# Attention stage: score/exp look-ahead, depth of the exponential buffer, and interleaving of row-max work on the tensor engine

A Trainium2 kernel in raw Bass, reviewed for correctness before it was run.

## The reference

~~~python
import numpy as np
import jax
import jax.numpy as jnp
def _softmax(x, axis=-1):
    return jax.nn.softmax(x, axis=axis)
def _gelu(x):
    return jax.nn.gelu(x, approximate=True)
def _silu(x):
    return jax.nn.silu(x)
def _sigmoid(x):
    return jax.nn.sigmoid(x)
def _layernorm(x, axis=-1, eps=1e-05):
    m = jnp.mean(x, axis=axis, keepdims=True)
    v = jnp.var(x, axis=axis, keepdims=True)
    return (x - m) / jnp.sqrt(v + eps)
def _scatter_add(tgt, idx, src, axis=0):
    return tgt.at[idx].add(src)
def _segment_sum(src, seg, n):
    return jax.ops.segment_sum(src, seg, n)
kernel_name = 'mk_seq_postln_d1_jaxref_r4_d491ce'
def setup_inputs(seed: int=0):
    np.random.seed(seed)
    _w = jnp.asarray
    def _L0_attn_setup():
        import jax, jax.numpy as jnp
        import numpy as np
        from math import sqrt
        D, H, B, L = (256, 16, 2, 512)
        DK = D // H
        def linear(x, w, b):
            return x @ w.T + b
        def conv1d(x, w, b, padding, groups=1):
            y = jax.lax.conv_general_dilated(x, w, window_strides=(1,), padding=(padding,), dimension_numbers=('NCH', 'OIH', 'NCH'), feature_group_count=groups)
            return y + b[None, :, None]
        key = jax.random.key(seed)
        ks = jax.random.split(key, 26)
        def n(k, shape, s=0.02):
            return jax.random.normal(k, shape, jnp.float32) * s
        return {'x': jax.random.normal(ks[0], (B, L, D), jnp.float32), 'Wq_w': n(ks[1], (D, D)), 'Wq_b': n(ks[2], (D,)), 'Wk_w': n(ks[3], (D, D)), 'Wk_b': n(ks[4], (D,)), 'Wv_w': n(ks[5], (D, D)), 'Wv_b': n(ks[6], (D,)), 'convq_w': n(ks[7], (D, D, 3)), 'convq_b': n(ks[8], (D,)), 'convk_w': n(ks[9], (D, D, 3)), 'convk_b': n(ks[10], (D,)), 'qproj_w': n(ks[11], (D, 2 * D)), 'qproj_b': n(ks[12], (D,)), 'kproj_w': n(ks[13], (D, 2 * D)), 'kproj_b': n(ks[14], (D,)), 'tau1_w': n(ks[15], (2 * D, 1, 3)), 'tau1_b': n(ks[16], (2 * D,)), 'tau2_w': n(ks[17], (H, 2 * D, 1)), 'tau2_b': n(ks[18], (H,)), 'del1_w': n(ks[19], (2 * D, 1, 3)), 'del1_b': n(ks[20], (2 * D,)), 'del2_w': n(ks[21], (H, 2 * D, 1)), 'del2_b': n(ks[22], (H,)), 'out_w': n(ks[23], (D, D)), 'out_b': n(ks[24], (D,))}
    _L0_attn_in = _L0_attn_setup()
    def _L0_ffn_setup():
        import jax, jax.numpy as jnp
        import numpy as np
        BLOCK = 32
        BETA = 4.0
        RANGE_SCALE = 0.5
        FP4_MAX = 6.0
        TINY = 1e-30
        def _fp4_round(a):
            e = jnp.clip(jnp.floor(jnp.log2(jnp.maximum(a, TINY))), 0.0, 2.0)
            step = jnp.exp2(e - 1.0)
            return jnp.round(a / step) * step
        def mxfp4_pseudo_quant(x, delta, block_size=BLOCK, beta=BETA, range_scale=RANGE_SCALE):
            shp = x.shape
            xb = x.reshape(-1, block_size)
            amax = jnp.max(jnp.abs(xb), axis=-1, keepdims=True)
            e = jnp.floor(jnp.log2(jnp.maximum(amax, TINY)))
            scale = jnp.where(amax > 0, jnp.exp2(e - 2.0), 1.0)
            d = range_scale * jnp.tanh(beta * delta)
            scale = scale * jnp.exp2(d)
            xs = xb / scale
            q = jnp.sign(xs) * _fp4_round(jnp.clip(jnp.abs(xs), 0.0, FP4_MAX))
            y = scale * (xs + jax.lax.stop_gradient(q - xs))
            return y.reshape(shp)
        key = jax.random.key(seed)
        ks = jax.random.split(key, 5)
        B, S, D_IN, D_OUT = (4, 2048, 256, 256)
        x = jax.random.normal(ks[0], (B, S, D_IN), dtype=jnp.float32)
        weight = jax.random.normal(ks[1], (D_OUT, D_IN), dtype=jnp.float32) * 0.02
        bias = jax.random.normal(ks[2], (D_OUT,), dtype=jnp.float32) * 0.02
        delta_w = jax.random.normal(ks[3], (D_OUT, D_IN // BLOCK), dtype=jnp.float32) * 0.01
        delta_act = jax.random.normal(ks[4], (1,), dtype=jnp.float32) * 0.01
        return {'x': x, 'weight': weight, 'bias': bias, 'delta_w': delta_w, 'delta_act': delta_act}
    _L0_ffn_in = _L0_ffn_setup()
    _d = {'L0_attn_x': _L0_attn_in['x'], 'L0_attn_Wq_w': _L0_attn_in['Wq_w'], 'L0_attn_Wq_b': _L0_attn_in['Wq_b'], 'L0_attn_Wk_w': _L0_attn_in['Wk_w'], 'L0_attn_Wk_b': _L0_attn_in['Wk_b'], 'L0_attn_Wv_w': _L0_attn_in['Wv_w'], 'L0_attn_Wv_b': _L0_attn_in['Wv_b'], 'L0_attn_convq_w': _L0_attn_in['convq_w'], 'L0_attn_convq_b': _L0_attn_in['convq_b'], 'L0_attn_convk_w': _L0_attn_in['convk_w'], 'L0_attn_convk_b': _L0_attn_in['convk_b'], 'L0_attn_qproj_w': _L0_attn_in['qproj_w'], 'L0_attn_qproj_b': _L0_attn_in['qproj_b'], 'L0_attn_kproj_w': _L0_attn_in['kproj_w'], 'L0_attn_kproj_b': _L0_attn_in['kproj_b'], 'L0_attn_tau1_w': _L0_attn_in['tau1_w'], 'L0_attn_tau1_b': _L0_attn_in['tau1_b'], 'L0_attn_tau2_w': _L0_attn_in['tau2_w'], 'L0_attn_tau2_b': _L0_attn_in['tau2_b'], 'L0_attn_del1_w': _L0_attn_in['del1_w'], 'L0_attn_del1_b': _L0_attn_in['del1_b'], 'L0_attn_del2_w': _L0_attn_in['del2_w'], 'L0_attn_del2_b': _L0_attn_in['del2_b'], 'L0_attn_out_w': _L0_attn_in['out_w'], 'L0_attn_out_b': _L0_attn_in['out_b'], 'L0_ffn_weight': _L0_ffn_in['weight'], 'L0_ffn_bias': _L0_ffn_in['bias'], 'L0_ffn_delta_w': _L0_ffn_in['delta_w'], 'L0_ffn_delta_act': _L0_ffn_in['delta_act']}
    _x0 = _d['L0_attn_x']
    _d['L0_attn_x'] = jax.random.normal(jax.random.fold_in(jax.random.key(seed), 1), (2, 2048, 256), dtype=_x0.dtype)
    del _x0
    return _d
def reference(L0_attn_x, L0_attn_Wq_w, L0_attn_Wq_b, L0_attn_Wk_w, L0_attn_Wk_b, L0_attn_Wv_w, L0_attn_Wv_b, L0_attn_convq_w, L0_attn_convq_b, L0_attn_convk_w, L0_attn_convk_b, L0_attn_qproj_w, L0_attn_qproj_b, L0_attn_kproj_w, L0_attn_kproj_b, L0_attn_tau1_w, L0_attn_tau1_b, L0_attn_tau2_w, L0_attn_tau2_b, L0_attn_del1_w, L0_attn_del1_b, L0_attn_del2_w, L0_attn_del2_b, L0_attn_out_w, L0_attn_out_b, L0_ffn_weight, L0_ffn_bias, L0_ffn_delta_w, L0_ffn_delta_act):
    def _L0_attn_ref(x, Wq_w, Wq_b, Wk_w, Wk_b, Wv_w, Wv_b, convq_w, convq_b, convk_w, convk_b, qproj_w, qproj_b, kproj_w, kproj_b, tau1_w, tau1_b, tau2_w, tau2_b, del1_w, del1_b, del2_w, del2_b, out_w, out_b):
        import jax, jax.numpy as jnp
        import numpy as np
        from math import sqrt
        D, H, B, L = (256, 16, 2, 512)
        DK = D // H
        def linear(x, w, b):
            return x @ w.T + b
        def conv1d(x, w, b, padding, groups=1):
            y = jax.lax.conv_general_dilated(x, w, window_strides=(1,), padding=(padding,), dimension_numbers=('NCH', 'OIH', 'NCH'), feature_group_count=groups)
            return y + b[None, :, None]
        b_, l_, _ = x.shape
        q_in = linear(x, Wq_w, Wq_b).transpose(0, 2, 1)
        Q3 = conv1d(q_in, convq_w, convq_b, (1, 1))
        Q_cat = jnp.concatenate([q_in, Q3], axis=1).transpose(0, 2, 1)
        Q = linear(Q_cat, qproj_w, qproj_b).reshape(b_, l_, H, DK).transpose(0, 2, 1, 3)
        k_in = linear(x, Wk_w, Wk_b).transpose(0, 2, 1)
        K3 = conv1d(k_in, convk_w, convk_b, (1, 1))
        K_cat = jnp.concatenate([k_in, K3], axis=1).transpose(0, 2, 1)
        K = linear(K_cat, kproj_w, kproj_b).reshape(b_, l_, H, DK).transpose(0, 2, 1, 3)
        V = linear(x, Wv_w, Wv_b).reshape(b_, l_, H, DK).transpose(0, 2, 1, 3)
        x_conv = x.transpose(0, 2, 1)
        tau = jax.nn.sigmoid(conv1d(jax.nn.gelu(conv1d(x_conv, tau1_w, tau1_b, (1, 1), groups=D), approximate=False), tau2_w, tau2_b, (0, 0)))
        delta = jax.nn.sigmoid(conv1d(jax.nn.gelu(conv1d(x_conv, del1_w, del1_b, (1, 1), groups=D), approximate=False), del2_w, del2_b, (0, 0)))
        scores = jnp.einsum('bhqd,bhkd->bhqk', Q, K) / sqrt(DK)
        scores = scores * tau[..., None] + delta[:, :, None, :]
        attn = jax.nn.softmax(scores, axis=-1)
        out = jnp.einsum('bhqk,bhkd->bhqd', attn, V)
        out = out.transpose(0, 2, 1, 3).reshape(b_, l_, D)
        return linear(out, out_w, out_b)
    def _L0_ffn_ref(x, weight, bias, delta_w, delta_act):
        import jax, jax.numpy as jnp
        import numpy as np
        BLOCK = 32
        BETA = 4.0
        RANGE_SCALE = 0.5
        FP4_MAX = 6.0
        TINY = 1e-30
        def _fp4_round(a):
            e = jnp.clip(jnp.floor(jnp.log2(jnp.maximum(a, TINY))), 0.0, 2.0)
            step = jnp.exp2(e - 1.0)
            return jnp.round(a / step) * step
        def mxfp4_pseudo_quant(x, delta, block_size=BLOCK, beta=BETA, range_scale=RANGE_SCALE):
            shp = x.shape
            xb = x.reshape(-1, block_size)
            amax = jnp.max(jnp.abs(xb), axis=-1, keepdims=True)
            e = jnp.floor(jnp.log2(jnp.maximum(amax, TINY)))
            scale = jnp.where(amax > 0, jnp.exp2(e - 2.0), 1.0)
            d = range_scale * jnp.tanh(beta * delta)
            scale = scale * jnp.exp2(d)
            xs = xb / scale
            q = jnp.sign(xs) * _fp4_round(jnp.clip(jnp.abs(xs), 0.0, FP4_MAX))
            y = scale * (xs + jax.lax.stop_gradient(q - xs))
            return y.reshape(shp)
        x_q = mxfp4_pseudo_quant(x, delta_act)
        w_q = mxfp4_pseudo_quant(weight, delta_w.reshape(-1, 1))
        return jnp.einsum('bsd,od->bso', x_q, w_q) + bias
    x = L0_attn_x
    x = _layernorm(x + _L0_attn_ref(x, L0_attn_Wq_w, L0_attn_Wq_b, L0_attn_Wk_w, L0_attn_Wk_b, L0_attn_Wv_w, L0_attn_Wv_b, L0_attn_convq_w, L0_attn_convq_b, L0_attn_convk_w, L0_attn_convk_b, L0_attn_qproj_w, L0_attn_qproj_b, L0_attn_kproj_w, L0_attn_kproj_b, L0_attn_tau1_w, L0_attn_tau1_b, L0_attn_tau2_w, L0_attn_tau2_b, L0_attn_del1_w, L0_attn_del1_b, L0_attn_del2_w, L0_attn_del2_b, L0_attn_out_w, L0_attn_out_b), axis=-1)
    x = _layernorm(x + _L0_ffn_ref(x, L0_ffn_weight, L0_ffn_bias, L0_ffn_delta_w, L0_ffn_delta_act), axis=-1)
    return x
_drawn_inputs = setup_inputs
def setup_inputs(seed=0):
    import zlib
    import numpy as np
    out = dict(_drawn_inputs(seed))
    spreads = {}
    factors = {'L0_attn_Wq_w': 8.0,
     'L0_attn_Wq_b': 8.0,
     'L0_attn_Wk_w': 8.0,
     'L0_attn_Wk_b': 64.0,
     'L0_attn_Wv_w': 8.0,
     'L0_attn_Wv_b': 4.495,
     'L0_attn_convq_w': 8.0,
     'L0_attn_convq_b': 8.0,
     'L0_attn_convk_w': 8.0,
     'L0_attn_convk_b': 200.0,
     'L0_attn_qproj_w': 8.0,
     'L0_attn_qproj_b': 8.0,
     'L0_attn_kproj_w': 8.0,
     'L0_attn_kproj_b': 200.0,
     'L0_attn_tau1_w': 25.328,
     'L0_attn_tau1_b': 32.247,
     'L0_attn_tau2_w': 22.442,
     'L0_attn_tau2_b': 63.369,
     'L0_attn_del1_w': 47.131,
     'L0_attn_del1_b': 64.0,
     'L0_attn_del2_w': 46.813,
     'L0_attn_del2_b': 200.0,
     'L0_attn_out_w': 4.512,
     'L0_ffn_bias': 2.919,
     'L0_ffn_delta_w': 3.943,
     'L0_attn_out_b': 5.136}
    for name, (base, spread) in spreads.items():
        noise = np.random.default_rng([zlib.crc32(name.encode()), seed]).standard_normal(out[name].shape)
        drawn = base * np.exp(spread * noise) if base else spread * noise
        out[name] = jnp.asarray(drawn.astype(out[name].dtype))
    for name, factor in factors.items():
        out[name] = (out[name] * factor).astype(out[name].dtype)
    return out
~~~

## The kernel before

This version passed the check below.

Parts that the change does not touch are left out, as marked.

~~~python
from contextlib import ExitStack
import concourse.bass as bass
from concourse import mybir
F32 = mybir.dt.float32
BF16 = mybir.dt.bfloat16
I32 = mybir.dt.int32
ALU = mybir.AluOpType
ACT = mybir.ActivationFunctionType
AX = mybir.AxisListType
P = 128
NB, L, D = 2, 2048, 256
H, DK = 16, 16
CT = D // P
TAPS = 3
LP = L + TAPS - 1
CH = 512
NQ = L // CH
NCHUNK = NB * NQ
TT = CH // P
HG = 4
NG = NB * H // HG
NIT = NG * NQ
KT = L // P
TERMS = 6
ROW_AUG = TERMS * DK
ROW_MAX = ROW_AUG + 3
K_S = ROW_MAX
K_ST = ROW_MAX + 3
Q_PARTS = (0, 0, 0, 1, 1, 2)
K_PARTS = (0, 1, 2, 0, 1, 0)
VW = DK + 1
BLOCK = 32
NBLK = D // BLOCK
EPS = 1e-5
TINY = 1e-30
LN2 = 0.6931471805599453
EXPONENT = 0x7F800000
GROUP_DMAS = 2 * TERMS + 1
# ... lines 39 to 46 left out
def quantise(nc, link, v, x, n, work, scratch, small, factor):
# ... lines 48 to 53 left out
    if factor.shape[-1] == 1:
        link(nc.vector.tensor_scalar(sc, p2, 0.25, factor, ALU.mult, ALU.mult))
    else:
        link(nc.vector.scalar_tensor_tensor(sc, p2, 0.25, factor, ALU.mult, ALU.mult))
    link(nc.vector.reciprocal(rs, sc))
    link(nc.vector.tensor_tensor(blocks(work), blocks(x), wide(rs), ALU.mult))
    link(nc.vector.tensor_scalar(work, work, 6.0, -6.0, ALU.min, ALU.max))
    link(nc.vector.tensor_scalar(scratch.bitcast(I32), work.bitcast(I32), EXPONENT, None, ALU.bitwise_and))
    link(nc.vector.tensor_scalar(scratch, scratch, 1.0, 0.75 * 2.0**23, ALU.max, ALU.mult))
# ... lines 63 to 65 left out
def layer_kernel(nc, t, out):
    dram = lambda name, shape, dt: nc.dram_tensor(name, shape, dt, kind="Internal").ap()
# ... lines 68 to 73 left out
    with ExitStack() as top:
        def sb(ctx, name, shape, dt=F32):
            return ctx.enter_context(nc.sbuf_tensor(name, shape, dt))
        def sem(name):
            return top.enter_context(nc.semaphore(name))
        ps = top.enter_context(nc.psum_tensor("ps", [P, 8, CH], F32))
        k_set = sb(top, "k_set", [P, 2 * HG * L], BF16)
        q_set = sb(top, "q_set", [P, 2 * HG * L], BF16)
        v_all = sb(top, "v_all", [P, NB * KT, H, VW])
        ident_b = sb(top, "ident_b", [P, P], BF16)
        ident_f = sb(top, "ident_f", [P, P])
# ... lines 85 to 95 left out
        def group_load(eng, b, h0, off, done):
            for dst, src, parts in ((k_set, k_parts, K_PARTS), (q_set, q_parts, Q_PARTS)):
                for r, part in enumerate(parts):
                    eng.dma_start(
                        dst[DK * r:DK * (r + 1), bass.ds(off, HG * L)].rearrange("d (h l) -> d h l", h=HG),
# ... lines 101 to 117 left out
        N_X, N_DW = CT + 2, 8
        with ExitStack() as s1:
# ... lines 120 to 130 left out
            N_W = 3
            with nc.Block() as block:
                @block.sync
                def _(sp):
                    for s, side in enumerate("qk"):
                        sp.dma_start(conv[:, s], t[f"conv{side}"].rearrange("(a p) t c -> p a t c", p=P)).then_inc(w_loaded[s], 16)
                        sp.dma_start(proj[:, s], t[f"proj{side}"].rearrange("(a p) o -> p a o", p=P)).then_inc(w_loaded[s], 16)
# ... lines 138 to 150 left out
                def _(act):
                    act.dma_start(fd[:], t["ffn_dw"].rearrange("(a p) k -> p a k", p=P)).then_inc(fd_loaded, 16)
                    act.dma_start(da[:], t["ffn_da"].partition_broadcast(P)).then_inc(fd_loaded, 16)
                    for k, name in enumerate(("tau", "del")):
                        act.dma_start(dw_w[:, k], t[f"{name}1w"].rearrange("(a p) r t -> p a r t", p=P)).then_inc(dw_loaded, 16)
                        act.dma_start(dw_b[:, k], t[f"{name}1b"].rearrange("(a p) r -> p a r", p=P)).then_inc(dw_loaded, 16)
# ... lines 157 to 165 left out
                def _(pool):
# ... lines 167 to 169 left out
                    pool.wait_ge(ident_ready, 3)
                    for n, ones in enumerate((k_set[ROW_AUG:P, :], q_set[ROW_AUG:P, :], v_all[:, :, :, DK:VW])):
                        nc.gpsimd.memset(ones, 1.0).then_inc(ones_set, 1)
                        pool.wait_ge(ones_set, n + 1)
# ... lines 174 to 177 left out
                def _(pe):
# ... lines 179 to 195 left out
                    for s in range(2):
                        for o in range(CT):
# ... lines 198 to 200 left out
                            pairs += [(proj[:, s, CT + m, cols], b_conv[:, s, m:m + 1]) for m in range(CT)]
                            for k, group in enumerate((pairs, pairs[:CT], pairs[2 * CT:3 * CT])):
                                for n, (w, v) in enumerate(group):
                                    last = nc.tensor.matmul(column(k), w, v, start=(n == 0), stop=(n == len(group) - 1))
                    last.then_inc(beta_full, 1)
                @block.vector
                def _(dve):
# ... lines 208 to 210 left out
                    for s in range(2):
                        for t_ in range(TAPS):
                            dve.wait_ge(d_full, TAPS * s + t_ + 1)
                            for c in range(CT):
                                src = ps[:, 3 * s + t_, D * c:D * (c + 1)]
                                if t_ == 1:
                                    nc.vector.tensor_tensor(d_t[:, s, c, t_, :], src, proj[:, s, c, :], ALU.add).then_inc(d_out, 1)
                                else:
                                    nc.vector.tensor_copy(d_t[:, s, c, t_, :], src).then_inc(d_out, 1)
                    for s in range(2):
# ... lines 221 to 233 left out
        with ExitStack() as s2:
# ... lines 235 to 262 left out
            dve2 = sem("dve2")
            edges = lambda q: [(0, slice(1 if q == 0 else 0, CH - 1 if q == NQ - 1 else CH))] + \
                ([(1, slice(0, 1))] if q == 0 else []) + ([(2, slice(CH - 1, CH))] if q == NQ - 1 else [])
            COMBOS = [(k, c, r) for c in range(CT) for r in range(2) for k in range(2)]
            DVE2 = 8 + (2 * CT + 1) * 3
            with nc.Block() as block:
# ... lines 269 to 309 left out
                def _(act):
# ... lines 311 to 315 left out
                    with act.Fori(0, NB, 1) as b:
                        for q in range(NQ):
# ... lines 318 to 322 left out
                            for o in range(CT):
# ... lines 324 to 328 left out
                                last.then_inc(k_evac, 1)
                            for j, (k, c, r) in enumerate(COMBOS):
                                act.wait_ge(conv_done, 8 * n + j + 1)
                                y = hid[:, k, c, r]
# ... lines 333 to 340 left out
                    pool.wait_ge(x_loaded, 16 * N_X)
                    pool.wait_ge(x1_loaded, 16 * CT)
                    with pool.Fori(0, NCHUNK, 1) as n:
                        pool.wait_ge(v_full, 2 * n + 2)
                        nc.gpsimd.tensor_copy(x_v[:], x_t[:, :, bass.ds(n // NQ, 1), bass.ds((n % NQ) * CH + 1, CH)]
                                              .rearrange("p c b l -> p c (b l)")).then_inc(x_ready, 1)
                @block.vector
                def _(dve):
                    dve.sem_inc(q_evac, CT)
                    dve.sem_inc(k_split, CT)
                    dve.sem_inc(v_evac, 2)
                    dve.sem_inc(d_split, 1)
                    dve.wait_ge(dw_loaded, 16 * N_DW)
                    dve.wait_ge(x_loaded, 16 * N_X)
                    dve.wait_ge(x1_loaded, 16 * CT)
                    def split(link, x, parts, done):
                        left = rem[x.start_partition():x.start_partition() + x.shape[0]]
                        link(nc.vector.tensor_copy(parts[:, 0], x))
                        link(nc.vector.tensor_tensor(left, x, parts[:, 0], ALU.subtract))
                        link(nc.vector.tensor_copy(parts[:, 1], left))
                        nc.vector.tensor_tensor(parts[:, 2], left, parts[:, 1], ALU.subtract).then_inc(done, 1)
                    with dve.Fori(0, NB, 1) as b:
                        for q in range(NQ):
                            n = b * NQ + q
                            link = chain(dve, dve2, n * DVE2)
                            for tap in (0, 2):
                                for j, (k, c, r) in enumerate(COMBOS):
                                    y = hid[:, k, c, r]
                                    if tap == 0:
                                        dve.wait_ge(mid_ready, 8 * n + j + 1)
                                    else:
                                        dve.wait_ge(dve2, n * DVE2 + j + 1)
                                    ins = nc.vector.scalar_tensor_tensor(
                                        y, x_t[:, c, bass.ds(b, 1), q * CH + tap:q * CH + tap + CH].rearrange("p b l -> p (b l)"),
                                        dw_w[:, k, c, r, tap:tap + 1], y, ALU.mult, ALU.add)
                                    ins.then_inc(dve2 if tap == 0 else conv_done, 1)
                            link.count[0] = 8
                            for o in range(CT):
                                dve.wait_ge(k_evac, CT * n + o + 1 + CT)
                                dve.wait_ge(k_stored[o], 16 * n + 16)
                                split(link, kx[:, o], k_sp[:, o], k_split)
                            for v in range(2):
                                dve.wait_ge(v_full, 2 * n + v + 3)
                                nc.vector.tensor_tensor(
                                    v_all[:, bass.ds(n * TT + 2 * v, 2), :, 0:DK], ps[:, 4 + v, :].rearrange("p (a h d) -> p a h d", a=2, h=H),
                                    bv_bc[:].rearrange("p (h d) -> p h d", h=H).unsqueeze(1).broadcast_to([P, 2, H, DK]), ALU.add).then_inc(v_evac, 1)
                            dve.wait_ge(td_ready, n + 2)
                            dve.wait_ge(d_stored, 16 * n + 16)
                            split(link, td[32:32 + H], d_sp[32:32 + H], d_split)
                            for o in range(CT):
                                dve.wait_ge(q_full, CT * n + o + 1)
                                dve.wait_ge(tau_loaded, 32 * n + 32)
                                for which, cols in edges(q):
                                    last = nc.vector.scalar_tensor_tensor(qx[:, o, cols], ps[:, 2 + o, cols], side_bias[:, 0, o, which:which + 1],
                                                                          tau_r[:, o, cols], ALU.add, ALU.mult)
                                last.then_inc(q_evac, 1)
                            for o in range(CT):
                                dve.wait_ge(q_evac, CT * n + o + 1 + CT)
                                dve.wait_ge(q_stored[o], 16 * n + 16)
                                split(link, qx[:, o], q_sp[:, o], q_split)
                            assert link.count[0] == DVE2
                @block.tensor
                def _(pe):
                    pe.sem_inc(td_full, 1)
                    pe.sem_inc(v_full, 2)
                    pe.wait_ge(x_loaded, 16 * N_X)
                    pe.wait_ge(x1_loaded, 16 * CT)
                    pe.wait_ge(dw_loaded, 16 * N_DW)
                    with pe.Fori(0, NB, 1) as b:
                        for q in range(NQ):
                            n = b * NQ + q
                            x = lambda c, lo: x_t[:, c, bass.ds(b, 1), lo:lo + CH].rearrange("p b l -> p (b l)")
                            def project(side, bank, o, done):
                                for m in range(TAPS * CT):
                                    c, tap = m // TAPS, m % TAPS
                                    last = nc.tensor.matmul(ps[:, bank, :], m_t[:, side, c, tap, P * o:P * (o + 1)], x(c, q * CH + tap),
                                                            start=(m == 0), stop=(m == TAPS * CT - 1))
                                last.then_inc(done, 1)
                            for o in range(CT):
                                pe.wait_ge(k_evac, CT * n + o + 1)
                                project(1, o, o, k_full)
                            for v in range(2):
                                pe.wait_ge(x_ready, n + 1)
                                pe.wait_ge(v_evac, 2 * n + v + 1)
                                for a in range(2):
                                    for c in range(CT):
                                        last = nc.tensor.matmul(ps[:, 4 + v, D * a:D * (a + 1)], x_v[:, c, (2 * v + a) * P:(2 * v + a + 1) * P],
                                                                wv_t[:, c, :], start=(c == 0), stop=(c == CT - 1))
                                last.then_inc(v_full, 1)
                            pe.wait_ge(td_ready, n + 1)
                            for j, (k, c, r) in enumerate(COMBOS):
                                pe.wait_ge(gelu_done, 8 * n + j + 1)
                                last = nc.tensor.matmul(ps[32 * k:32 * k + H, 6, :], pw_w[:, k, 2 * c + r, :], hid[:, k, c, r, :],
                                                        start=(j < 2), stop=(j >= 6))
                            last.then_inc(td_full, 1)
                            for o in range(CT):
                                pe.wait_ge(q_evac, CT * n + o + 1)
                                project(0, 2 + o, o, q_full)
        early.close()
        with ExitStack() as s3:
            E_BUFS = 4
            v_grp = sb(s3, "v_grp", [P, KT, HG, 32])
            e = sb(s3, "e", [P, E_BUFS, HG * CH])
            ev = sb(s3, "ev", [P, CH])
            mx = sb(s3, "mx", [P, HG * TT, NQ])
            nm = sb(s3, "nm", [P, HG * TT])
            nm_rem = sb(s3, "nm_rem", [P, 2, HG * TT])
            nm_pad = sb(s3, "nm_pad", [P, P], BF16)
            nm_parts = nm_pad[:, 0:3 * HG * TT].rearrange("p (h t q) -> p h t q", h=HG, t=3)
            nm_rows = sb(s3, "nm_rows", [3 * HG * TT, P], BF16)
            st_full = sem("st_full")
            e_ready = sem("e_ready")
            pv_done = sem("pv_done")
            v_ready = sem("v_ready")
            v_zero = sem("v_zero")
            att_evac = sem("att_evac")
            att_stored = sem("att_stored")
            s_full = sem("s_full")
            s_free = sem("s_free")
            nm_ready = sem("nm_ready")
            rows_set = sem("rows_set")
            dve3 = sem("dve3")
            NM_LINKS = 4
            ROWS_INC = 16 * HG
            UNITS = HG * TT * NQ
            LEAD = 24
            DEFER = 6
            ROWS_AT = 13
            bank = lambda slot: 5 + slot % 3
            class Segment:
                def __init__(self, items, base, first=False):
                    self.items, self.base, self.first = items, base, first
                def wait_bank(self, pe, s):
                    if s >= 3:
                        pe.wait_ge(s_free, self.base + (s - 2))
                    elif s < 2 and not self.first:
                        pe.wait_ge(s_free, self.base - (1 - s))
                def wait_item(self, dve, s):
                    dve.wait_ge(s_full, self.base + (s + 1))
            def with_rows(units, j):
                at = 1 + max(n for n, u in enumerate(units) if u[0] == j)
                at = min(at + DEFER, len(units))
                return units[:at] + [(j, "rows")] + units[at:]
            lead_in = Segment(with_rows([(0, u) for u in range(UNITS)] + [(1, u) for u in range(LEAD)], 0), 0, first=True)
            steady = with_rows([(1, u) for u in range(LEAD, UNITS)] + [(2, u) for u in range(LEAD)], 1)
            ending = with_rows([(1, u) for u in range(LEAD, UNITS)], 1)
            assert len(lead_in.items) % 3 == 2 and len(steady) % 3 == 2
            segment = lambda i, items: Segment(items, i * len(steady) + len(lead_in.items))
            def offsets(j):
                keys = (j // NQ) % 2 * (HG * L)
                return keys, keys + (j % NQ) * CH
            def pe_item(pe, seg, s, i, where):
                j, u = seg.items[s]
                if u == "rows":
                    pe.wait_ge(nm_ready, i + j + 1)
                    seg.wait_bank(pe, s)
                    nc.tensor.transpose(ps[:, bank(s), 0:P // 2].bitcast(BF16), nm_pad[:], ident_b[:]).then_inc(s_full, 1)
                else:
                    h, qt, kc = u // (TT * NQ), u // NQ % TT, u % NQ
                    keys, queries = where[j]
                    seg.wait_bank(pe, s)
                    nc.tensor.matmul(ps[:, bank(s), :], q_set[0:K_S, bass.ds(queries + (h * L + qt * P), P)],
                                     k_set[0:K_S, bass.ds(keys + (h * L + kc * CH), CH)], start=True, stop=True).then_inc(s_full, 1)
            def dve_items(dve, seg, i):
                parts = lambda t_: nm_parts[:, :, t_]
                cols = lambda x: x.rearrange("p (h q) -> p h q", h=HG)
                todo = []
                def negated(n):
                    if n == 0:
                        link(nc.vector.tensor_reduce(nm[:], mx[:], AX.X, ALU.max, negate=True))
                    else:
                        dve.wait_ge(dve3, chain_base + n)
                        src, part = (nm[:] if n < 3 else nm_rem[:, 0]), (n - 1) // 2
                        if n % 2:
                            nc.vector.tensor_copy(parts(part), cols(src)).then_inc(dve3, 1)
                        elif n == 2:
                            nc.vector.tensor_tensor(cols(nm_rem[:, 0]), cols(src), parts(0), ALU.subtract).then_inc(dve3, 1)
                        else:
                            nc.vector.tensor_tensor(parts(2), cols(src), parts(1), ALU.subtract).then_inc(nm_ready, 1)
                last_unit = max(n for n, (j, u) in enumerate(seg.items) if u == UNITS - 1)
                for s, (j, u) in enumerate(seg.items):
                    if u == "rows":
                        for n in todo:
                            negated(n)
                        todo = []
                        seg.wait_item(dve, s)
                        dve.wait_ge(rows_set, (i + j + 1) * ROWS_INC)
                        nc.vector.tensor_copy(nm_rows[:], ps[0:3 * HG * TT, bank(s), 0:P // 2].bitcast(BF16)).then_inc(s_free, 1)
                        continue
                    seg.wait_item(dve, s)
                    nc.vector.reduce_max(mx[:, u // NQ, u % NQ:u % NQ + 1], ps[:, bank(s), :], AX.X).then_inc(s_free, 1)
                    if s == last_unit:
                        dve.wait_ge(s_free, seg.base + (s + 1))
                        chain_base = (i + j) * NM_LINKS
                        link = chain(dve, dve3, chain_base)
                        negated(0)
                        todo = [1, 2, 3, 4]
                    elif todo:
                        negated(todo.pop(0))
            def act_rows(act, j, seg):
                act.wait_ge(s_free, seg.base + (next(s for s, item in enumerate(seg.items) if item[1] == "rows") + 1))
                _, queries = offsets(j)
                for h in range(HG):
                    act.dma_start(q_set[ROW_MAX:ROW_MAX + 3, bass.ds(queries + h * L, CH)].rearrange("t (a l) -> t a l", a=TT),
                                  nm_rows[h * 3 * TT:(h + 1) * 3 * TT, :]).then_inc(rows_set, 16)
            with nc.Block() as block:
                @block.tensor
                def _(pe):
                    pe.sem_inc(pv_done, E_BUFS)
                    for s in range(len(lead_in.items)):
                        pe_item(pe, lead_in, s, 0, {0: (0, 0), 1: (0, CH)})
                    def st(i, kt, pair, where):
                        keys, queries = where
                        pe.wait_ge(e_ready, 2 * KT * i + (2 * kt + pair + 1))
                        for h in (2 * pair, 2 * pair + 1):
                            last = nc.tensor.matmul(ps[:, h, :], k_set[0:K_ST, bass.ds(keys + (h * L + kt * P), P)],
                                                    q_set[0:K_ST, bass.ds(queries + h * L, CH)], start=True, stop=True)
                        last.then_inc(st_full, 1)
                    def pv(i, kt):
                        if kt == 0:
                            pe.wait_ge(att_evac, i + 1)
                        if kt % 4 == 0:
                            pe.wait_ge(v_ready, 4 * i + (kt // 4 + 1))
                        pe.wait_ge(e_ready, 2 * KT * i + (2 * kt + 4))
                        for h in range(HG):
                            last = nc.tensor.matmul(ps[32 * h:32 * (h + 1), 4, :], v_grp[:, kt, h, :], e[:, kt % E_BUFS, h * CH:(h + 1) * CH],
                                                    start=(kt == 0), stop=(kt == KT - 1))
                        last.then_inc(pv_done, 1)
                    def iteration(i, items, more):
                        seg = segment(i, items) if items else None
                        fixed = isinstance(i, int)
                        where = {j: offsets(i + j) if fixed else tuple(pe.snap(r) for r in offsets(i + j))
                                 for j in ((0, 1, 2) if more and len(items) == len(steady) else (0, 1) if more else (0,))}
                        if len(items) == len(steady):
                            pe.wait_ge(group_loaded, (i + 2) // NQ * (16 * GROUP_DMAS) + 16 * GROUP_DMAS)
                        spots = KT * 2 if len(items) == len(steady) else KT * 3 // 2
                        issued = 0
                        for d in range(KT // 2):
                            for n, (kt, pair) in enumerate((2 * d + 2 + n // 2, n % 2) for n in range(4)):
                                if kt < KT:
                                    st(i, kt, pair, where[0])
                                elif more:
                                    if kt == KT and pair == 0:
                                        pe.wait_ge(rows_set, ROWS_INC * (i + 3))
                                    st(i + 1, kt - KT, pair, where[1])
                                upto = min(len(items) * (4 * d + n + 1) // spots, len(items))
                                for s in range(issued, upto):
                                    pe_item(pe, seg, s, i, where)
                                issued = upto
                            pv(i, 2 * d)
                            pv(i, 2 * d + 1)
                    pe.wait_ge(rows_set, ROWS_INC * 2)
                    for kt in range(2):
                        for pair in range(2):
                            st(0, kt, pair, offsets(0))
                    with pe.Fori(0, NIT - 2, 1) as i:
                        iteration(i, steady, True)
                    iteration(NIT - 2, ending, True)
                    iteration(NIT - 1, [], False)
                @block.scalar
                def _(act):
                    act.sem_inc(e_ready, 2)
                    act.sem_inc(att_evac, 1)
                    act.sem_inc(rows_set, ROWS_INC)
                    act_rows(act, 0, lead_in)
                    def exps(i, kt):
                        for pair in range(2):
                            act.wait_ge(st_full, 2 * KT * i + (2 * kt + pair + 1))
                            if pair == 0:
                                act.wait_ge(pv_done, KT * i + (kt + 1))
                            nc.scalar.activation(e[:, kt % E_BUFS, 2 * pair * CH:2 * (pair + 1) * CH],
                                                 ps[:, 2 * pair:2 * pair + 2, :].rearrange("p a q -> p (a q)"), ACT.Exp).then_inc(e_ready, 1)
                    def iteration(i, items):
                        seg = segment(i, items)
                        for kt in range(2, KT):
                            exps(i, kt)
                            if kt == ROWS_AT and items:
                                act_rows(act, i + 1, seg)
                        if items:
                            for kt in range(2):
                                exps(i + 1, kt)
                        act.wait_ge(pv_done, KT * i + (KT + E_BUFS))
                        act.wait_ge(att_stored, 16 * i + 16)
                        nc.scalar.activation(ev[:], ps[:, 4, :], ACT.Copy).then_inc(att_evac, 1)
                    for kt in range(2):
                        exps(0, kt)
                    with act.Fori(0, NIT - 2, 1) as i:
                        iteration(i, steady)
                    iteration(NIT - 2, ending)
                    iteration(NIT - 1, [])
                    act.wait_ge(rows_set, ROWS_INC * (NIT + 1))
                @block.vector
                def _(dve):
                    nc.vector.memset(nm_pad[:], 0.0)
                    dve_items(dve, lead_in, 0)
                    with dve.Fori(0, NIT - 2, 1) as i:
                        dve_items(dve, segment(i, steady), i)
                    dve_items(dve, segment(NIT - 2, ending), NIT - 2)
                @block.gpsimd
                def _(pool):
                    def refill(i, c):
                        g = i // NQ
                        nc.gpsimd.tensor_copy(
                            v_grp[:, 4 * c:4 * (c + 1), :, 0:VW],
                            v_all[:, bass.ds(g // 4 * KT + 4 * c, 4), bass.ds(g % 4 * HG, HG), :]).then_inc(v_ready, 1)
                    nc.gpsimd.memset(v_grp[:], 0.0).then_inc(v_zero, 1)
                    pool.wait_ge(v_zero, 1)
                    for c in range(4):
                        refill(0, c)
                    with pool.Fori(0, NIT - 1, 1) as i:
                        for c in range(4):
                            pool.wait_ge(pv_done, KT * i + (4 * c + 4 + E_BUFS))
                            refill(i + 1, c)
                @block.sync
                def _(sp):
                    sp.sem_inc(att_stored, 16)
                    def store(i):
                        sp.wait_ge(att_evac, i + 2)
                        sp.dma_start(att[bass.ds(i, 1)].rearrange("i p q -> (i p) q"), ev[:]).then_inc(att_stored, 16)
                    def four(g):
                        for q in range(NQ):
                            store(g * NQ + q)
                    four(0)
                    with sp.Fori(1, NG - 1, 1) as g:
                        sp.wait_ge(st_full, g * (2 * KT * NQ))
                        group_load(sp, (g + 1) // 4, (g + 1) % 4 * HG, (g + 1) % 2 * (HG * L), group_loaded)
                        four(g)
                    four(NG - 1)
                    sp.wait_ge(att_stored, 16 * (NIT + 1))
                    sp.wait_ge(group_loaded, 16 * GROUP_DMAS * NG)
        with ExitStack() as s4:
            z = sb(s4, "z", [P, CH])
            rz = sb(s4, "rz", [P, CH])
            a_t = sb(s4, "a_t", [P, 2, CT, CH])
            r_t = sb(s4, "r_t", [P, 2, CT, CH])
            x_in = sb(s4, "x_in", [P, 2, TT, D])
            y1 = sb(s4, "y1", [P, TT, D])
            yb = sb(s4, "yb", [P, TT, D])
            work = sb(s4, "work", [P, TT, D])
            scr = sb(s4, "scr", [P, TT, D])
            xq = sb(s4, "xq", [P, TT, D])
            xq_t = sb(s4, "xq_t", [P, TT, CT, P])
            o_sb = sb(s4, "o_sb", [P, 2, TT, D])
            stats = [sb(s4, f"stats{k}", [P, TT, 6]) for k in range(2)]
            mv = [sb(s4, f"mv{k}", [P, TT, 2]) for k in range(2)]
            std = [sb(s4, f"std{k}", [P, TT]) for k in range(2)]
            rstd = [sb(s4, f"rstd{k}", [P, TT]) for k in range(2)]
            shift = [sb(s4, f"shift{k}", [P, TT]) for k in range(2)]
            small = [sb(s4, f"small{n}", [P, TT * NBLK]) for n in range(3)]
            z_loaded, z_ready, z_stored = sem("z_loaded"), sem("z_ready"), sem("z_stored")
            fq_ready, ft_full, fw_ready = sem("fq_ready"), sem("ft_full"), sem("fw_ready")
            a_loaded = [sem(f"a_loaded{n}") for n in range(2)]
            x_in_loaded = [sem(f"x_in_loaded{n}") for n in range(2)]
            x_biased = sem("x_biased")
            a_norm = sem("a_norm")
            o_full = sem("o_full")
            mean = [sem(f"mean{k}") for k in range(2)]
            root = [sem(f"root{k}") for k in range(2)]
            affine = [sem(f"affine{k}") for k in range(2)]
            y_ready = sem("y_ready")
            y_biased = sem("y_biased")
            xq_ready = sem("xq_ready")
            t_full, t_evac = sem("t_full"), sem("t_evac")
            f_full = sem("f_full")
            out_ready = sem("out_ready")
            out_stored = [sem(f"out_stored{n}") for n in range(2)]
            chain_norm = [sem(f"chain_norm{k}") for k in range(2)]
            chain_quant, chain_w = sem("chain_quant"), sem("chain_w")
            dve_step, sp_step4 = sem("dve_step"), sem("sp_step4")
            A_INC, QUANT_LINKS = 16 * 2 * HG, 11
            tok = lambda bank0, a: ps[:, bank0 + a // 2, (a % 2) * D:(a % 2 + 1) * D]
            def at_least(n, k):
                return not isinstance(n, int) or n >= k
            def chunks(eng, step, tail=None):
                for n in range(2):
                    step(n, 0, n)
                with eng.Fori(1, NCHUNK // 2, 1) as m:
                    for p in range(2):
                        step(m * 2 + p, m, p)
                if tail:
                    tail()
            with nc.Block() as block:
                @block.sync
                def _(sp):
                    for p in range(2):
# ... lines 726 to 779 left out
                def _(pe):
# ... lines 781 to 816 left out
                    def step(n, m, p):
                        project(n, p)
                        if isinstance(n, int) and n == 0:
                            pe.wait_ge(fw_ready, 1)
                        else:
                            linear(n - 1)
                    chunks(pe, step, lambda: linear(NCHUNK - 1))
# ... lines 824 to 848 left out
                def _(dve):
# ... lines 850 to 874 left out
                    def step(n, m, p):
                        moments(0, n, o_full, 0)
                        if at_least(n, 1):
                            scale_shift(0, n)
                            moments(1, n - 1, f_full, 4)
                            scale_shift(1, n - 1)
                        else:
                            scale_shift(0, n)
                        dve.wait_ge(y_ready, n + 1)
# ... lines 884 to 892 left out
def kernel(**inputs):
    import numpy as np
    import concourse.bacc as bacc
    from concourse.bass_utils import run_bass_kernel_spmd
    a = {k.removeprefix("L0_"): np.asarray(v) for k, v in inputs.items()}
    x = a["attn_x"]
    x_t = np.zeros((CT, P, NB, LP), x.dtype)
# ... lines 900 to 912 left out
    arrays |= {"wv": a["attn_Wv_w"].T, "bv": a["attn_Wv_b"], "wo": a["attn_out_w"].T, "bo": a["attn_out_b"],
               "ffn_w": a["ffn_weight"], "bf": a["ffn_bias"], "ffn_dw": a["ffn_delta_w"], "ffn_da": a["ffn_delta_act"]}
    arrays = {f"in_{k}": np.ascontiguousarray(v) for k, v in arrays.items()}
    nc = bacc.Bacc("TRN2", target_bir_lowering=False, num_devices=1)
    t = {k[3:]: nc.dram_tensor(k, v.shape, mybir.dt.from_np(v.dtype), kind="ExternalInput").ap() for k, v in arrays.items()}
    out = nc.dram_tensor("out", (NB * L, D), F32, kind="ExternalOutput").ap()
# ... lines 919 to 922 left out
~~~

## The change

The attention loop used to issue scores two key tiles ahead and then run two value products together. This version makes the look-ahead a parameter, `AHEAD = 1`, so each key tile's scores are followed directly by one value product. With less in flight, the exponential buffer `e` shrinks from four slots to three. The row-max matmuls of later query chunks are spread over three spots per key tile instead of two, to fill the tensor engine's gaps more evenly.

~~~diff
--- before.py
+++ after.py
@@ -437,9 +437,10 @@
                                 pe.wait_ge(q_evac, CT * n + o + 1)
                                 project(0, 2 + o, o, q_full)
         early.close()
         with ExitStack() as s3:
-            E_BUFS = 4
+            AHEAD = 1
+            E_BUFS = 3
             v_grp = sb(s3, "v_grp", [P, KT, HG, 32])
             e = sb(s3, "e", [P, E_BUFS, HG * CH])
             ev = sb(s3, "ev", [P, CH])
             mx = sb(s3, "mx", [P, HG * TT, NQ])
@@ -572,26 +573,30 @@
                         where = {j: offsets(i + j) if fixed else tuple(pe.snap(r) for r in offsets(i + j))
                                  for j in ((0, 1, 2) if more and len(items) == len(steady) else (0, 1) if more else (0,))}
                         if len(items) == len(steady):
                             pe.wait_ge(group_loaded, (i + 2) // NQ * (16 * GROUP_DMAS) + 16 * GROUP_DMAS)
-                        spots = KT * 2 if len(items) == len(steady) else KT * 3 // 2
+                        spots = KT * 3 if len(items) == len(steady) else KT * 9 // 4
                         issued = 0
-                        for d in range(KT // 2):
-                            for n, (kt, pair) in enumerate((2 * d + 2 + n // 2, n % 2) for n in range(4)):
+                        def some_items(spot):
+                            nonlocal issued
+                            upto = min(len(items) * (spot + 1) // spots, len(items))
+                            for s in range(issued, upto):
+                                pe_item(pe, seg, s, i, where)
+                            issued = upto
+                        for k in range(KT):
+                            kt = k + AHEAD
+                            for pair in range(2):
                                 if kt < KT:
                                     st(i, kt, pair, where[0])
                                 elif more:
                                     if kt == KT and pair == 0:
                                         pe.wait_ge(rows_set, ROWS_INC * (i + 3))
                                     st(i + 1, kt - KT, pair, where[1])
-                                upto = min(len(items) * (4 * d + n + 1) // spots, len(items))
-                                for s in range(issued, upto):
-                                    pe_item(pe, seg, s, i, where)
-                                issued = upto
-                            pv(i, 2 * d)
-                            pv(i, 2 * d + 1)
+                                some_items(3 * k + pair)
+                            pv(i, k)
+                            some_items(3 * k + 2)
                     pe.wait_ge(rows_set, ROWS_INC * 2)
-                    for kt in range(2):
+                    for kt in range(AHEAD):
                         for pair in range(2):
                             st(0, kt, pair, offsets(0))
                     with pe.Fori(0, NIT - 2, 1) as i:
                         iteration(i, steady, True)
@@ -611,19 +616,19 @@
                             nc.scalar.activation(e[:, kt % E_BUFS, 2 * pair * CH:2 * (pair + 1) * CH],
                                                  ps[:, 2 * pair:2 * pair + 2, :].rearrange("p a q -> p (a q)"), ACT.Exp).then_inc(e_ready, 1)
                     def iteration(i, items):
                         seg = segment(i, items)
-                        for kt in range(2, KT):
+                        for kt in range(AHEAD, KT):
                             exps(i, kt)
                             if kt == ROWS_AT and items:
                                 act_rows(act, i + 1, seg)
                         if items:
-                            for kt in range(2):
+                            for kt in range(AHEAD):
                                 exps(i + 1, kt)
                         act.wait_ge(pv_done, KT * i + (KT + E_BUFS))
                         act.wait_ge(att_stored, 16 * i + 16)
                         nc.scalar.activation(ev[:], ps[:, 4, :], ACT.Copy).then_inc(att_evac, 1)
-                    for kt in range(2):
+                    for kt in range(AHEAD):
                         exps(0, kt)
                     with act.Fori(0, NIT - 2, 1) as i:
                         iteration(i, steady)
                     iteration(NIT - 2, ending)
~~~

## The check

The check is the build for the chip, then a run in the instruction-level simulator with its race detector on. The run must end, and the outputs must be finite and agree with the reference within bounds. The ways it can end:

A. it passes
B. a data race: two accesses to the same memory (SBUF, PSUM or DRAM) that nothing orders, a PSUM bank conflict among them
C. a semaphore race: a wait that different increments can meet, or an increment or clear that is not ordered with a wait and can change what the wait sees
D. deadlock or hang: instructions wait on each other for ever, whether the build finds the cycle, the simulator stops, or the run times out
E. NaN or inf turns up in an output or on the way
F. wrong values: finite, but they differ from the reference by more than the check allows
G. a read of memory that was never written or still holds another tile's data, or an access out of bounds
H. the build refuses the kernel: no space, an operand or instruction that the hardware rules do not allow, or a check of the builder such as low-precision accumulation
I. the chip stops the program with an error

## The review, before the run

**Exponential buffer `e` (least trusted).** ACT writes `e[:, kt % E_BUFS, ...]` in `exps`, and PE reads `e[:, kt % E_BUFS, ...]` in `pv`. The guard against reuse is `act.wait_ge(pv_done, KT * i + (kt + 1))`, with `pv_done` pre-credited by `pe.sem_inc(pv_done, E_BUFS)`.

Let g = 16i + kt. With a credit of 3, the wait means that value products up to g − 3 are finished. That is right only if the slot's previous user is g − 3 or earlier. The slot is indexed by `kt`, though, not g, and KT = 16.
- With four slots, 16 % 4 = 0, so the rotation continued across iterations.
- With three slots, 16 % 3 = 1. Tiles 13, 14, 15 use slots 1, 2, 0, and the next iteration's tiles 0, 1, 2 use slots 0, 1, 2.
- Tile 0 of iteration i+1 therefore takes slot 0 directly after tile 15 of iteration i.

For i = 0, `exps(1, 0)` waits for `pv_done >= 17`, which is 14 real products (tiles 0 to 13). It needs tile 15's product.

Other ordering was looked for:
- At k = 15 PE issues `st(i + 1, 0, 0)`, `st(i + 1, 0, 1)` and items, and only then `pv(i, 15)`. So `st_full >= 33`, which `exps(1, 0)` also awaits, is reached before `pv(0, 15)` is issued.
- `st(1, 0, 1)` waits for `e_ready >= 34`, the end of tile 15's second exp. At that moment ACT is free to start `exps(1, 0)` pair 0, which overwrites heads 0 and 1 of slot 0.
- PE still has two score matmuls and any items before `pv(0, 15)` reads those heads.
- `act.wait_ge(pv_done, KT * i + (KT + E_BUFS))` does cover tile 15, but it stands after `exps(i + 1, kt)` in program order.

Nothing orders the ACT write with the PE read, and the two also meet in time. An exp over 1024 columns takes roughly a microsecond. This recurs at all 31 iteration boundaries. Tiles 1 and 2 are safe: their slots were last used by tiles 13 and 14, and they wait for products 14 and 15.

**Score banks 0 to 3.** `st` waits for `e_ready >= 2*KT*i + 2*kt + pair + 1` with a credit of 2, so the previous tile's exp of that pair is done. Safe for either look-ahead.

**Bank 4.** `pv(i, 0)` waits for `att_evac >= i + 1`. ACT evacuates after all 16 products. ACT runs `exps(i+1, 0)` first, and PE needs that exp for `st(i+1, 1)`. No cycle.

**Item counts.** Steady has 65 items over 48 spots, and spot 47 gives 65. Ending has 41 over 36 spots and finishes after `pv(i, 11)`. The empty list issues none. `nonlocal issued` binds the local of `iteration`.

**Row maxima.** In the steady list "rows" is item 46, issued at spot 34 (k = 11). ACT waits for it after tile 13, and PE needs it at k = 15. `nm_ready` follows item 43, so no deadlock. In the ending list rows are item 40 at spot 35, also before `ROWS_AT`.

**Banks 5 to 7.** `wait_bank` and `wait_item` count by segment, and item order is unchanged. Safe.

**`v_grp` refill.** Pool waits for `pv_done >= KT*i + 4c + 4 + E_BUFS`, which follows the new credit. Safe.

**Group loads.** `st_full >= g * (2*KT*NQ)` still means that all scores of earlier groups are done. Safe.

**Space, dtypes, initialisation.** `e` only shrinks, and each slot is written before it is read. Numerics are unchanged apart from the overwrite, which could also give wrong values, but the race detector should report the conflict first.

Chances: A 3%, B 91%, C 1%, D 2%, E 0.5%, F 2%, G 0.5%, H 0%, I 0%.
Forecast: B.

## The result

The version failed with a data race.

~~~text
RaceCondition: Single-core race (core 0)
READ(e) without proper synchronization with prior op WRITE(e) which is Activation instruction #223, but this READ is only synchronized with Activation instructions through #222.
Prior Instruction I-4269 : ACT Activation wait:S[pv_done]>=R[Activation_tmp_4266] out=[dt.float32@e_set:[[6144, 128], [1, 1024]]] in=[dt.float32@ps_set:[[4096, 128], [1, 1024]], 0, 1, 0] func=ActivationFunctionType.Exp  update:S[e_ready]++1
Current Instruction I-3570 :  PE Matmult wait:S[e_ready]>=R[PE_tmp_3567] out=[dt.float32@ps_set+2048:[[4096, 32], [1, 512]]] in=[dt.float32@e_set:[[6144, 128], [1, 512]], dt.float32@v_grp_set+1920:[[2048, 128], [1, 32]]] start_tensor_calc=False stop_tensor_calc=True tile_size=(128, 32) tile_position=(0, 0) 
~~~

## The repair

A later version passed the same check. Against the failing version:

~~~diff
--- before.py
+++ after.py
@@ -433,19 +433,19 @@
                                 last = nc.tensor.matmul(ps[32 * k:32 * k + H, 6, :], pw_w[:, k, 2 * c + r, :], hid[:, k, c, r, :],
                                                         start=(j < 2), stop=(j >= 6))
                             last.then_inc(td_full, 1)
                             for o in range(CT):
                                 pe.wait_ge(q_evac, CT * n + o + 1)
                                 project(0, 2 + o, o, q_full)
         early.close()
         with ExitStack() as s3:
             AHEAD = 1
-            E_BUFS = 3
+            E_BUFS = 4
             v_grp = sb(s3, "v_grp", [P, KT, HG, 32])
             e = sb(s3, "e", [P, E_BUFS, HG * CH])
             ev = sb(s3, "ev", [P, CH])
             mx = sb(s3, "mx", [P, HG * TT, NQ])
             nm = sb(s3, "nm", [P, HG * TT])
             nm_rem = sb(s3, "nm_rem", [P, 2, HG * TT])
             nm_pad = sb(s3, "nm_pad", [P, P], BF16)
             nm_parts = nm_pad[:, 0:3 * HG * TT].rearrange("p (h t q) -> p h t q", h=HG, t=3)
             nm_rows = sb(s3, "nm_rows", [3 * HG * TT, P], BF16)
~~~

## Why

**The fault.** Two lines disagree once `E_BUFS` is 3. The slot is picked by the tile number within one iteration, `e[:, kt % E_BUFS, ...]`. The guard counts tiles over the whole run: `act.wait_ge(pv_done, KT * i + (kt + 1))`, with the credit `pe.sem_inc(pv_done, E_BUFS)`.

With a credit of 3, the wait before tile kt of iteration i is met by 16i + kt − 2 real products. That covers everything up to the tile three places earlier. It protects the slot only if the slot's last user was at least three places earlier. Within an iteration it was. Across the boundary tile 0's was not, because `KT` is 16 and 16 % 3 = 1.

| New tile in i+1 | Slot | Slot's last user in i | Products the wait guarantees in i |
|---|---|---|---|
| 0 | 0 | tile 15 | tiles 0 to 13 |
| 1 | 1 | tile 13 | tiles 0 to 14 |
| 2 | 2 | tile 14 | tiles 0 to 15 |

Only tile 0 is unprotected.

**The order of events.** At k = 15 of a steady iteration the tensor engine issues `st(i + 1, 0, 0)`, row-max items, `st(i + 1, 0, 1)`, one more item, and then `pv(i, 15)` (the ending list has no items left there). Of tile 15's two exps, the first of these waits for the first alone. Once it has run, `st_full` reaches the value that `exps(i + 1, 0)` awaits. ACT may then start on slot 0 as soon as it has finished tile 15's second exp. `pv(i, 15)` waits for that same second exp, so that exp can release both, and nothing orders them. The wait that would cover tile 15, `act.wait_ge(pv_done, KT * i + (KT + E_BUFS))`, stands after `exps(i + 1, kt)`.

**The message.**
- The read has `v_grp_set+1920`. One key tile of `v_grp` is 4 × 32 = 128 elements, and 1920 = 15 × 128, so this is tile 15, head 0. `stop_tensor_calc=True` agrees.
- It reads `e_set` at offset 0, which is slot 15 % 3 = 0.
- The write covers 1024 columns of `e_set` from offset 0, and its input starts at `ps_set` offset 0. That is pair 0 into slot 0, and pair 0 alone waits on `pv_done`, as printed.
- The read is synchronised through #222 and the write is #223. This fits tile 15's second exp followed directly by tile 0's first exp of the next iteration.

**The repair.** Its single line, `E_BUFS = 4`, makes 16 % 4 = 0, so the slots rotate without a break over the boundary. Tile 0 of i+1 takes slot 0 after tile 12 of i. With a credit of 4, its wait needs 16i + 13 real products, which are tiles 0 to 12. The credit, ACT's wait before the evacuation and the pool's `v_grp` refill wait all follow `E_BUFS`. This cures the fault, since the read is now ordered before the overwrite.

`AHEAD = 1`, the new spots and `some_items` stayed and passed with four slots, so they are not at fault by themselves.

**Not settled.** The waits sit in registers and #223 may count ACT work from parts left out, so the message does not fix the trip. Whether the simulated read returned overwritten values is not shown. Keeping three slots by carrying the slot number across iterations would satisfy the same arithmetic; not run.

## On a chip

Very likely yes: the last value product of an iteration could read heads 0 and 1 of tile 15 after ACT has begun to overwrite them with the next query chunk's exps, giving wrong attention with no wait to prevent it. The code shows the missing order, and the Trainium skill's "Trainium Architecture — The Big Picture" says engines run in parallel and that unsynchronised access to the same memory is a real hazard. No chip run is shown.

## The review in hindsight

The review was right, and named the pair of accesses that the tool reported: tile 0's first exp of the next iteration against the value product of tile 15, in slot 0. The deciding step was "The slot is indexed by `kt`, though, not g, and KT = 16." It compared the slot rule with the counting rule instead of checking the credit alone. It then computed the wait at the boundary (14 real products against the 16 needed).

It also looked for accidental ordering through `st_full`, `e_ready` and the later `pv_done` wait, and showed that none of them comes in time. Its clearance of the item spread, the row timing and bank 4 is borne out by the repaired version, which kept those lines and passed.

## What to carry to other kernels

When a ring buffer's depth changes, check that the slot index and the semaphore count wrap together. If the index restarts every iteration while the count runs on, check that the depth divides the iteration's length, or that another wait covers the boundary. Work out the first slots after the boundary with numbers: who used the slot last, and how many completions the wait guarantees once the initial credit is taken off. A credit that follows the depth constant is no proof, because it can be right for every tile inside an iteration and still fall short at the boundary.
